# A change to a kernel

A Trainium2 kernel in raw Bass. Each change is traced through the code before it is run; then its result is given, and at the end why.

## The inputs

From the reference program:

~~~python
kernel_name = 'mk_early_fusion_d2_tok_img256_r4_729ce2'
~~~

The reference program's inputs, by name, type and shape:

~~~text
x: float32 [32, 64, 64, 3]
txt: float32 [32, 128, 64]
L0_tok_fc0_w: float32 [3, 32]
L0_tok_fc0_b: float32 [32]
L0_tok_sw0: float32 [32, 32, 20, 20]
L0_tok_cw0: float32 [32, 32]
L0_tok_cb0: float32 [32]
L0_tok_sw1: float32 [32, 32, 20, 20]
L0_tok_cw1: float32 [32, 32]
L0_tok_cb1: float32 [32]
L0_tok_sw2: float32 [32, 32, 20, 20]
L0_tok_cw2: float32 [32, 32]
L0_tok_cb2: float32 [32]
L0_tok_sw3: float32 [32, 32, 20, 20]
L0_tok_cw3: float32 [32, 32]
L0_tok_cb3: float32 [32]
L0_tok_fc1_w: float32 [32, 64]
L0_tok_fc1_b: float32 [64]
L0_tok_fc2_w: float32 [64, 1]
L0_tok_fc2_b: float32 [1]
L0_attn_W_ih: float32 [64, 64]
L0_attn_W_hh: float32 [64, 64]
L0_attn_b_ih: float32 [64]
L0_attn_b_hh: float32 [64]
L0_ffn_gate_w: float32 [64, 8]
L0_ffn_gate_b: float32 [8]
L0_ffn_w1: float32 [8, 64, 256]
L0_ffn_b1: float32 [8, 256]
L0_ffn_w2: float32 [8, 256, 64]
L0_ffn_b2: float32 [8, 64]
L1_attn_Wq: float32 [512, 64]
L1_attn_Wk: float32 [64, 64]
L1_attn_Wv: float32 [64, 64]
L1_attn_Wo: float32 [64, 512]
L1_ffn_Wq_pk: float32 [64, 512]
L1_ffn_pk_keys: float32 [2, 64, 8, 32]
L1_ffn_Wq: float32 [64, 512]
L1_ffn_keys_table: float32 [32768, 64]
L1_ffn_values_table: float32 [32768, 64]
L1_ffn_Wo: float32 [512, 64]
~~~

## The kernel

This version passes the check below. Parts that the changes do not touch are left out, as marked.

~~~python
import numpy as np
import concourse.bass as bass
from concourse import mybir
from contextlib import ExitStack
F32 = mybir.dt.float32
I32 = mybir.dt.int32
U32 = mybir.dt.uint32
ALU = mybir.AluOpType
ACT = mybir.ActivationFunctionType
AX = mybir.AxisListType
B, SIDE, WID, MODES, LAYERS = 32, 64, 32, 20, 4
Q4 = 4
GB = 1
GROUPS = B // (Q4 * GB)
POS = SIDE * SIDE
ROWQ = POS // 512
CHUNKS = MODES // Q4
KWQ = CHUNKS * MODES * 2
KWG = [(0, 4), (4, 4), (8, 4), (12, 4), (16, 2), (18, 2)]
KW2 = MODES // 2
TG = [(0, 3), (3, 3), (6, 2), (8, 2)]
TURN_AT = [0, 0, 1, 2]
F_T = ROWQ + len(KWG)
I_T = len(TG) + ROWQ
I_M = KW2 + ROWQ
T_LAYER = GB * (F_T + I_T)
M_LAYER = GB * F_T + CHUNKS + GB * I_M
M_IN = GB * ROWQ
M_GROUP = M_IN + LAYERS * M_LAYER + GB * ROWQ * 2
T_GROUP = LAYERS * T_LAYER + GB * ROWQ
CREDIT = 2
def fourier_constants():
    k, p = np.arange(MODES), np.arange(SIDE)
    ang = 2 * np.pi * np.outer(p, k) / SIDE
    cos, sin = np.cos(ang), np.sin(ang)
    f1 = np.zeros((2, SIDE, 2, MODES, 2))
    for a in range(2):
        f1[a, :, a, :, 0], f1[a, :, a, :, 1] = cos, -sin
    f2 = np.zeros((SIDE, 2, MODES, 2))
    f2[:, 0, :, 0], f2[:, 1, :, 0] = cos, sin
    f2[:, 0, :, 1], f2[:, 1, :, 1] = -sin, cos
    f2 /= SIDE
    g3 = np.zeros((2, MODES, 2, SIDE, 2, 2))
    for a in range(2):
        g3[a, :, 0, :, a, 0], g3[a, :, 1, :, a, 0] = cos.T, -sin.T
        g3[a, :, 0, :, a, 1], g3[a, :, 1, :, a, 1] = sin.T, cos.T
    twice = np.where(k == 0, 1.0, 2.0)[:, None] / SIDE
    g4 = np.zeros((2, MODES, 2, 2, SIDE))
    for a in range(2):
        g4[a, :, 0, a], g4[a, :, 1, a] = twice * cos.T, -twice * sin.T
    return [np.ascontiguousarray(x, np.float32) for x in (
        f1.reshape(128, 80), f2.reshape(128, 40), g3.reshape(80, 256), g4.reshape(80, 128))]
SEQ, D = 192, 64
PAIRS = B // 2
TOK = 2 * SEQ
NT3 = TOK // 128
E, FF, CAP = 8, 256, 960
H, TOPK, NK = 8, 16, 64
CANDIDATES = [(0, 1, 0, 8), (1, 1, 0, 4), (2, 1, 0, 2), (3, 1, 0, 2), (4, 4, 0, 1),
              (0, 1, 8, 8), (1, 1, 4, 4), (2, 1, 2, 3), (3, 1, 2, 2), (4, 1, 1, 2), (5, 3, 1, 1), (8, 8, 0, 1)]
NC20 = sum(n * m for _, n, _, m in CANDIDATES[:5])
NC50 = sum(n * m for _, n, _, m in CANDIDATES)
assert sorted((i, j) for i0, n, j0, m in CANDIDATES for i in range(i0, i0 + n) for j in range(j0, j0 + m)) == [
    (i, j) for i in range(TOPK) for j in range(TOPK) if (i + 1) * (j + 1) <= TOPK]
LOOKUPS = [(h, 4, 0, NC20) for h in (0, 4)] + [(h, 2, 8, NC50) for h in (0, 2, 4, 6)]
EPS = 1e-5
FMAX = float(np.finfo(np.float32).max)
RING = 4
FRONT = [("xT", 0, 1), ("rnn", 1, 2), ("rnn_back", 2, 1),
         ("moeT", 0, 1), ("gate", 1, 1), ("place", 1, 1), ("hidA", 2, 8), ("hidB", 3, 8), ("expert", 0, 4), ("expertB", 1, 4),
         ("attT", 0, 1), ("qkvA", 2, 5), ("qkvB", 3, 5), ("scoreA", 2, 6), ("scoreB", 3, 6),
         ("z", 0, 2), ("z2", 1, 2), ("att", 2, 1),
         ("pkT", 0, 1), ("qpkA", 2, 2), ("qpkB", 3, 2), ("simA", 2, 3), ("simB", 3, 3)]
BACK = [("kvA", 2, 3), ("kvB", 3, 3), ("q5A", 2, 4), ("q5B", 3, 4), ("vwA", 2, 3),
        ("s5A", 2, 6), ("s5B", 3, 6), ("pt0", 0, 6), ("out", 1, 6)]
def number(plan, name, k):
    at = 0
    bank = next(b for n, b, _ in plan if n == name)
    for n, b, c in plan:
        if n == name:
            return bank, at + k
        if b == bank:
            at += c
def total(plan, bank):
    return sum(c for _, b, c in plan if b == bank)
PLANS = {"front": FRONT, "back": BACK}
TOP_STEPS = 11
STEPS = {"coords": [2] * (GB * ROWQ), "forward0": [2] * F_T, "mix0": [8] + [6] * (CHUNKS - 1) + [4], "inverse0": [1.5] * KW2 + [3] * ROWQ,
         "tokens": [3.5] * (GB * ROWQ),
         "rnn": [3, 3, 3, 3, 3, 2, 2, 3], "moe": [3, 3, 3, 3, 6, 4, 4] + [3] * E + [6],
         "att": [3, 3, 3, 3, 3] + [2.5] * 5 + [3] * 6 + [4, 4], "pk": [3, 3, 3, 3, 3, 3, 3, 3, 3, 3],
         "top": [3, 3, 3, 3, 4, 4, 5, 5, 5, 5, 2] * NT3,
         "back": [3] * 3 + [2.5] * 4 + [3] * 3 + [6] * 7 + [4], "keep_x": [2], "rows": [1] * NT3 * H}
STEPS.update({s + "1": STEPS[s + "0"] for s in ("forward", "mix", "inverse")})
BACK_IN = 3
U1 = 11
def when(section, mark):
    return float(np.interp(mark, range(len(STEPS[section]) + 1), np.cumsum([0] + STEPS[section])))
def weave(engine, chains, begun):
    ends = [sum(when(s, b) - when(s, a) for s, a, b in chain) for chain in chains]
    at = [0.0] * len(chains)
    left = [list(chain) for chain in chains]
    while any(left):
        first = None
        for n, chain in enumerate(left):
            while chain:
                section, a, b = chain[0]
                if section not in begun:
                    steps = engine.get(section)
                    steps = steps() if steps else iter(())
                    begun[section] = [next(steps, None), steps]
                mark = begun[section][0]
                if mark is not None and mark < b:
                    time = (at[n] + when(section, mark) - when(section, a)) / ends[n]
                    if first is None or time < first[0]: first = (time, section)
                    break
                at[n] += when(section, b) - when(section, a)
                chain.pop(0)
        if first:
            begun[first[1]][0] = next(begun[first[1]][1], None)
def whole(*sections):
    return [(s, 0, len(STEPS[s])) for s in sections]
LAYER_0, LAYER_1 = (tuple(s + str(n) for s in ("forward", "mix", "inverse")) for n in range(2))
def a_round(begin=(), layers=True, end=(), front=True, rows=True, back=True):
    tokenizer = [[*begin, *LAYER_0, "forward1"], ["mix1", "inverse1", *end]] if layers else [[], []]
    return [[[("back", 0, BACK_IN)] if back else []],
            [whole("rnn", "moe", "att", "pk") if front else [], whole(*tokenizer[0]), [("rows", 0, U1)] if rows else []],
            [whole("top") if front else [], [("back", BACK_IN, len(STEPS["back"]))] if back else [], whole(*tokenizer[1]),
             [("rows", U1, NT3 * H)] if rows else []],
            [whole("keep_x")]]
HALF = POS // 2
def early_fusion(nc, xT, fc0, sw, cwb, fc1, fc2, f1, f2, g3, g4, txt, wrnn, brnn, gw, w1, w2, b2, wq, wk, wv, wot, wpk, keysT, wq5, wo5,
                 table, ident_in, tri_in, iota_in, eight_in, hbase_in, later_in, out):
    tok = nc.dram_tensor("tokens", (B, POS), F32, kind="Internal").ap()
    ctx = ExitStack()
    with ctx:
        sb = lambda n, s, d=F32: ctx.enter_context(nc.sbuf_tensor(n, s, d))
        sem = lambda n: ctx.enter_context(nc.semaphore(n))
        TP = [ctx.enter_context(nc.psum_tensor(f"TP{i}", [128, 512], F32)) for i in range(2)]
        MM = [ctx.enter_context(nc.psum_tensor(f"MM{i}", [128, 512], F32)) for i in range(2)]
        PB = [ctx.enter_context(nc.psum_tensor(f"PB{i}", [128, 512], F32)) for i in range(4)]
        IMG = sb("IMG", [128, GB, POS])
        U = sb("U", [128, SIDE * 2 * MODES])
        COORDS = U[0:Q4 * 3, 0:HALF]
        ROW = U[0:Q4, 0:HALF]
        SPEC = sb("SPEC", [128, GB, 2 * MODES * MODES])
        TURN = sb("TURN", [128, 2, 512])
        AREAF = sb("AREAF", [128, KW2 * 128])
        TURN3 = AREAF[0:80, :].rearrange("p (k n) -> p k n", n=128)
        FHID = AREAF[:, 0:1024].rearrange("p (a n) -> p a n", a=2)
        BYMODE = sb("BYMODE", [128, Q4 * GB, KWQ])
        SW = sb("SW", [128, 2, MODES, WID])
        CONV = sb("CONV", [128, 129])
        F1, F2, G3, G4 = (sb(n, s) for n, s in (("F1", [128, 80]), ("F2", [128, 40]), ("G3", [80, 256]), ("G4", [80, 128])))
        FW0 = sb("FW0", [Q4 * 3, 128]); FB0 = sb("FB0", [128, 1])
        FW1 = sb("FW1", [128, 2, 128]); FB1 = sb("FB1", [128, 1])
        FW2 = sb("FW2", [128, 2, 4]); FB2 = sb("FB2", [4, 1])
        WRNN = sb("WRNN", [128, D]); BRNN = sb("BRNN", [128, 2]); BSUM = sb("BSUM", [128, 1])
        GW = sb("GW", [65, E]); W1 = sb("W1E", [65, E * FF]); W2 = sb("W2E", [128, 2 * E * D]); B2 = sb("B2E", [1, E * D])
        WQ = sb("WQ", [64, H * D]); WK = sb("WK", [64, D]); WV = sb("WV", [64, D]); WOT = sb("WOT", [128, 4, D])
        WPK = sb("WPK", [64, 512]); KB = sb("KB", [128, 4, 256]); W5 = sb("W5", [128, 512]); WQ5 = W5[0:64, :]; WO5 = W5[:, :].rearrange("p (h d) -> p h d", h=H)
        ID = sb("IDB", [128, 128]); TRI = sb("TRI", [128, 128]); ONES = sb("ONES", [128, 128])
        IOTA = sb("IOTA", [128, NC50]); EIGHT = sb("EIGHT", [128, E]); HBASE = sb("HBASE", [128, H])
        LATER = sb("LATER", [128, D], I32); NEG = sb("NEG", [128, 1]); BIG = sb("BIG", [128, 2])
        AREA1 = sb("AREA1", [128, 24 * SEQ]); AREA2 = sb("AREA2", [128, H * TOK]); AREA3 = sb("AREA3", [128, 4 * TOK]); AREA4 = sb("AREA4", [128, 3 * 512])
        SEARCH = sb("SEARCH", [128, 1600])
        X = sb("XH", [128, NT3, D]); N = sb("N", [128, NT3, D]); TMP = sb("TMP", [128, NT3, D])
        ST = sb("ST", [128, 6, NT3]); RS = sb("RS", [128, 2, SEQ]); NTR = sb("NTR", [65, TOK]); NT4 = sb("NT4", [64, TOK])
        LG = sb("LG", [128, NT3, E]); LE = sb("LE", [128, NT3, E]); OH = sb("OH", [128, NT3, E]); OHS = sb("OHS", [128, E])
        G1 = sb("G1", [128, 8, NT3]); HID = AREA3[:, 0:4 * TOK].rearrange("p (s n) -> p s n", s=4); Y = sb("Y", [128, NT3, D]); YM = sb("YM", [128, NT3, D])
        QT = AREA2[0:64, :].rearrange("p (h n) -> p h n", h=H); KT = sb("KT", [64, TOK]); VC = sb("VC", [64, TOK])
        P = AREA1[:, 0:24 * SEQ].rearrange("p (r t) -> p r t", t=SEQ); NM = sb("NM", [128, 24]); DEN = sb("DEN", [128, 24]); WON = AREA3[:, 0:12 * D].rearrange("p (r d) -> p r d", d=D); Z = AREA3[0:64, 12 * D:12 * D + 3 * SEQ].rearrange("p (c t) -> p c t", c=3)
        QPK = AREA2[:, 0:4 * TOK].rearrange("p (r t) -> p r t", t=TOK); SIM = AREA1[:, 0:3072].rearrange("p (t a k) -> p t a k", t=NT3, a=2)
        SIMR = SEARCH[:, 0:1024].rearrange("p (a k) -> p a k", a=2); V16 = sb("V16", [128, 2, H, TOPK]); I16 = sb("I16", [128, 2, H, TOPK], U32); IF = sb("IF", [128, 2, H, TOPK])
        C50, CI, CR = (SEARCH[:, 400 * n:400 * n + 400].rearrange("p (h c) -> p h c", h=H) for n in range(3))
        FV = sb("FV", [128, H, TOPK]); FP = sb("FP", [128, H, TOPK], U32); PF = sb("PF", [128, H, TOPK]); EQ = SEARCH[:, 800:1600]
        FS = sb("FS", [128, H, TOPK]); S8 = sb("S8", [128, 2, H])
        IDX = sb("IDX", [128, NT3, H, TOPK], I32); WT = sb("WT", [128, NT3, H, TOPK]); XK = sb("XK", [128, NT3, D]); NT2 = sb("NT2", [128, TOK]); NTK = NT2[64:128, :]
        XC = sb("XC", [128, NT3, D]); NTC = NT2[0:64, :]
        GATH = sb("GATH", [128, RING, TOPK, 2 * D]); KV = sb("KV", [128, NT3, H, 2 * D])
        Q5 = QT; KVT = sb("KVT", [128, H, TOK]); VW = AREA3[:, :].rearrange("p (t h d) -> p t h d", t=NT3, h=H)
        P5 = AREA1[:, 3072:4608].rearrange("p (s h t) -> p s h t", s=2, h=4); NM5 = sb("NM5", [128, 2, 4]); DEN5 = sb("DEN5", [128, 2, 4]); PT = AREA4[:, :].rearrange("p (s n) -> p s n", s=3)
        OUTB = sb("OUTB", [128, NT3, D])
        full = {(k, b): sem(f"{k}_full{b}") for k in PLANS for b in range(4)}
        empt = {(k, b): sem(f"{k}_out{b}") for k in PLANS for b in range(4)}
        PER = {"x_in": 80, "normed": 4, "shifted": 1, "exped": 1, "one_hot": 1, "h_kept": 1, "maxed": 24, "masked": 12,
               "rden": 2, "shift_top": NT3, "exp_top": NT3, "kept_idx": NT3, "kept_x": 1,
               "gather_free": NT3 * H, "weighted": 1, "maxed5": 12, "scaled5": 6, "out_sb": 1, "stored": 16, "multiplied": NT3 * H}
        S = {n: sem(n) for n in PER}
        gath = [sem(f"gathered{r}") for r in range(RING)]
        const_in, zeroed = sem("weights_in"), sem("buffers_zeroed")
        coords_in = sem("coords_in"); by_mode = sem("modes_side_by_side"); by_image = sem("images_side_by_side"); sw_in = [sem("sw_in0"), sem("sw_in1")]; conv_in = sem("conv_in")
        tp_full = sem("turned"); tp_out = sem("turned_out"); mm_full = sem("multiplied_full"); mm_out = sem("multiplied_out")
        row_out = sem("tokens_stored")
        passed = {x: sem(f"{x}_passed") for x in ("PE", "DVE", "Pool")}
        block = ctx.enter_context(nc.Block())
        def fence(e):
            e.sem_inc(passed[str(e.engine).split(".")[-1]], 1)
        def event(name, it, k):
            return S[name], (it + 1) * PER[name] + k
        def filled(kind, it, name, k=0):
            b, n = number(PLANS[kind], name, k)
            return full[kind, b], (it + 1) * total(PLANS[kind], b) + n + 1
        def emptied(kind, it, name, k=0):
            b, n = number(PLANS[kind], name, k)
            return empt[kind, b], (it + 1) * total(PLANS[kind], b) + n + 1
        def free(kind, it, name, k=0):
            b, n = number(PLANS[kind], name, k)
            return empt[kind, b], (it + 1) * total(PLANS[kind], b) + n
        def bank(kind, name):
            return number(PLANS[kind], name, 0)[0]
        def credits(e, names, banks=()):
            for n in names: e.sem_inc(S[n], PER[n])
            for k, b in banks:
                e.sem_inc(full[k, b], total(PLANS[k], b)); e.sem_inc(empt[k, b], total(PLANS[k], b))
        tokv = tok.rearrange("b (h w) -> (b h) w", w=D)
        def mm_group(g): return M_GROUP * g
        def mm_layer(g, l): return M_GROUP * g + M_IN + M_LAYER * l
        def tp_layer(g, l): return T_GROUP * g + T_LAYER * l
        def mm_last(g): return M_GROUP * g + M_IN + LAYERS * M_LAYER
        def tp_last(g): return T_GROUP * g + LAYERS * T_LAYER
        def sp_coords(e, g):
            for n in range(2 * GB):
                yield ROWQ // 2 * n
                if n: e.wait_ge(mm_full, CREDIT + mm_group(g) + ROWQ // 2 * n)
                else: e.wait_ge(row_out, 16 * 2 * GB * g + 16)
                e.dma_start(COORDS, xT[bass.ds((g * GB + n // 2) * (Q4 * 3), Q4 * 3), HALF * (n % 2):HALF * (n % 2) + HALF]).then_inc(coords_in, 16)
        def sp_chunk(e, l, c):
            e.dma_start(SW[:, c % 2, :, :].rearrange("p m o -> p (m o)"), sw[bass.ds((l * CHUNKS + c) * 128, 128), :]).then_inc(sw_in[c % 2], 16)
        def sp_forward(e, g, l):
            yield 0
            e.wait_ge(mm_full, CREDIT + mm_layer(g, l))
            sp_chunk(e, l, 0)
            sp_chunk(e, l, 1)
            e.wait_ge(mm_out, CREDIT + mm_layer(g, l))
            for a in range(Q4):
                r = slice(32 * a, 32 * a + 32)
                e.dma_start(CONV[r, r], cwb[bass.ds(l * WID, WID), 0:WID]).then_inc(conv_in, 16)
                e.dma_start(CONV[r, 128:129], cwb[bass.ds(l * WID, WID), WID:WID + 1], allow_slow_non_contiguous=True).then_inc(conv_in, 16)
        def turned(e, there, done):
            for a in range(Q4):
                for b in range(Q4):
                    m, i = BYMODE[32 * a:32 * a + 32, GB * b:GB * b + GB, :], SPEC[32 * b:32 * b + 32, :, KWQ * a:KWQ * a + KWQ]
                    e.dma_start(*((m, i) if there else (i, m))).then_inc(done, 16)
        def sp_mix(e, g, l):
            yield 0
            e.wait_ge(mm_out, CREDIT + mm_layer(g, l) + GB * F_T)
            e.wait_ge(by_image, 16 * Q4 * Q4 * (g * LAYERS + l) + 16)
            turned(e, True, by_mode)
            for c in range(2, CHUNKS):
                yield c - 0.8
                e.wait_ge(mm_full, CREDIT + mm_layer(g, l) + GB * F_T + c - 1)
                sp_chunk(e, l, c)
            yield CHUNKS + 0.1
            e.wait_ge(mm_out, CREDIT + mm_layer(g, l) + GB * F_T + CHUNKS)
            turned(e, False, by_image)
        def sp_tokens(e, g):
            for n in range(2 * GB):
                yield ROWQ // 2 * (n + 1) - 0.05
                e.wait_ge(tp_out, CREDIT + tp_last(g) + ROWQ // 2 * (n + 1))
                e.dma_start(tok[bass.ds((g * GB + n // 2) * Q4, Q4), HALF * (n % 2):HALF * (n % 2) + HALF], ROW).then_inc(row_out, 16)
        def t_coords(e, g):
            for n in range(GB * ROWQ):
                yield n
                if n % (ROWQ // 2) == 0:
                    e.wait_ge(coords_in, g * (2 * GB * 16) + 16 * (n // (ROWQ // 2)) + 16)
                c = n % (ROWQ // 2)
                p = mm_slot(e, mm_group(g), n)
                fence(e)
                e.matmul(p[:, :], FW0[:, :], COORDS[:, 512 * c:512 * c + 512], start=True, stop=True).then_inc(mm_full, 1)
        def mm_slot(e, base, n):
            e.wait_ge(mm_out, CREDIT + base + n - 1)
            return MM[n % 2]
        def tp_slot(e, base, n):
            e.wait_ge(tp_out, CREDIT + base + n - 1)
            return TP[n % 2]
        def t_forward(e, g, l, q):
            tb, mb = tp_layer(g, l) + q * F_T, mm_layer(g, l) + q * F_T
            def turn(c):
                t = tp_slot(e, tb, c)
                for j in range(4):
                    m = e.transpose(t[:, 128 * j:128 * j + 128], IMG[:, q, 512 * c + 128 * j:512 * c + 128 * j + 128], ID[:, :])
                m.then_inc(tp_full, 1)
            def along_w(c):
                e.wait_ge(tp_out, CREDIT + tb + c + 1)
                p = mm_slot(e, mb, c)
                for j in range(4):
                    m = e.matmul(p[:, 80 * j:80 * j + 80], TURN[:, c % 2, 128 * j:128 * j + 128], F1[:, :], start=True, stop=True)
                m.then_inc(mm_full, 1)
            yield 0
            if q == 0:
                e.wait_ge(mm_out, CREDIT + mb)
            turn(0)
            for c in range(ROWQ):
                yield c
                if c + 1 < ROWQ: turn(c + 1)
                yield c + 0.5
                along_w(c)
            yield ROWQ
            e.wait_ge(mm_out, CREDIT + mb + ROWQ)
            Uv = U[:, :].rearrange("p (k m) -> p k m", k=MODES)
            def turn2(i):
                t = tp_slot(e, tb, ROWQ + i)
                for j in range(KWG[i][1]):
                    m = e.transpose(t[:, 128 * j:128 * j + 128], Uv[:, KWG[i][0] + j, :], ID[:, :])
                m.then_inc(tp_full, 1)
            def along_h(i):
                e.wait_ge(tp_out, CREDIT + tb + ROWQ + i + 1)
                p = mm_slot(e, mb, ROWQ + i)
                for j in range(KWG[i][1]):
                    m = e.matmul(p[:, 40 * j:40 * j + 40], TURN[:, (ROWQ + i) % 2, 128 * j:128 * j + 128], F2[:, :], start=True, stop=True)
                m.then_inc(mm_full, 1)
            turn2(0)
            for i in range(len(KWG)):
                yield ROWQ + i
                if i + 1 < len(KWG): turn2(i + 1)
                yield ROWQ + i + 0.5
                along_h(i)
        def t_mix(e, g, l):
            mb = mm_layer(g, l) + GB * F_T
            yield 0
            e.wait_ge(by_mode, 16 * Q4 * Q4 * (g * LAYERS + l + 1))
            Bv = BYMODE[:, :, :].rearrange("p q (m r) -> p q m r", r=2)
            for c in range(CHUNKS):
                yield c
                per_layer = (CHUNKS + 1 - c % 2) // 2
                e.wait_ge(sw_in[c % 2], 16 * (per_layer * (g * LAYERS + l) + c // 2 + 1))
                p = mm_slot(e, mb, c)
                fence(e)
                pv = p[:, 0:Q4 * GB * MODES * 2].rearrange("p (q m r) -> p q m r", q=Q4 * GB, r=2)
                for k in range(MODES):
                    for a in range(Q4):
                        r = slice(32 * a, 32 * a + 32)
                        m = e.matmul(pv[r, :, k, :], SW[r, c % 2, k, :], Bv[r, :, c * MODES + k, :], start=True, stop=True)
                m.then_inc(mm_full, 1)
        def t_inverse(e, g, l, q):
            tb = tp_layer(g, l) + GB * F_T + q * I_T
            mb = mm_layer(g, l) + GB * F_T + CHUNKS + q * I_M
            yield 0
            if q == 0:
                e.wait_ge(mm_out, CREDIT + mb)
            e.wait_ge(by_image, 16 * Q4 * Q4 * (g * LAYERS + l + 1) + 16)
            def turn3(i):
                k0, n = TG[i]
                t = tp_slot(e, tb, i)
                for j in range(n):
                    m = e.transpose(t[0:80, 128 * j:128 * j + 128], SPEC[:, q, 80 * (k0 + j):80 * (k0 + j) + 80], ID[:, :])
                m.then_inc(tp_full, 1)
            for i in range(KW2):
                yield i
                for gi in range(len(TG)):
                    if TURN_AT[gi] == i: turn3(gi)
                yield i + 0.6
                for gi, (k0, n) in enumerate(TG):
                    if k0 == i: e.wait_ge(tp_out, CREDIT + tb + gi + 1)
                p = mm_slot(e, mb, i)
                e.matmul(p[:, 0:256], TURN3[:, i, :], G3[:, :], start=True, stop=True).then_inc(mm_full, 1)
            yield KW2
            e.wait_ge(mm_out, CREDIT + mb + KW2)
            if q == 0:
                e.wait_ge(conv_in, (g * LAYERS + l) * 128 + 128)
            def turn4(c):
                t = tp_slot(e, tb, len(TG) + c)
                for j in range(4):
                    m = e.transpose(t[0:80, 128 * j:128 * j + 128], U[:, 80 * (4 * c + j):80 * (4 * c + j) + 80], ID[:, :])
                m.then_inc(tp_full, 1)
            def back_w(c):
                p = mm_slot(e, mb, KW2 + c)
                e.matmul(p[:, :], CONV[:, 0:128], IMG[:, q, 512 * c:512 * c + 512], start=True, stop=False, skip_group_check=True)
                e.wait_ge(tp_out, CREDIT + tb + len(TG) + c + 1)
                for j in range(4):
                    m = e.matmul(p[:, 128 * j:128 * j + 128], TURN[0:80, c % 2, 128 * j:128 * j + 128], G4[:, :], start=False, stop=True, skip_group_check=True)
                m.then_inc(mm_full, 1)
            turn4(0)
            for c in range(ROWQ):
                yield KW2 + c
                if c + 1 < ROWQ: turn4(c + 1)
                yield KW2 + c + 0.5
                back_w(c)
        def t_tokens(e, g):
            mb, tb = mm_last(g), tp_last(g)
            yield 0
            e.wait_ge(mm_out, CREDIT + mb)
            for n in range(GB * ROWQ):
                yield n
                q, c = n // ROWQ, n % ROWQ
                for pr in range(2):
                    p = mm_slot(e, mb, 2 * n + pr)
                    e.matmul(p[:, :], FW1[:, pr, :], IMG[:, q, 512 * c:512 * c + 512], start=True, stop=True).then_inc(mm_full, 1)
                t = tp_slot(e, tb, n)
                yield n + 0.7
                for pr in range(2):
                    e.wait_ge(mm_out, CREDIT + mb + 2 * n + pr + 1)
                    fence(e)
                    m = e.matmul(t[0:4, :], FW2[:, pr, :], FHID[:, pr, :], start=(pr == 0), stop=(pr == 1))
                m.then_inc(tp_full, 1)
        def evac(e, base, n, dst, src, func=ACT.Copy, **kw):
            e.wait_ge(mm_full, CREDIT + base + n + 1)
            e.activation(dst, MM[n % 2][src] if not callable(src) else src(MM[n % 2]), func, **kw).then_inc(mm_out, 1)
        def a_forward(e, g, l, q):
            mb = mm_layer(g, l) + q * F_T
            Uf = U[:, :].rearrange("p (k h r) -> p h k r", k=MODES, r=2)
            for c in range(ROWQ):
                yield c + 0.9
                evac(e, mb, c, Uf[:, 8 * c:8 * c + 8, :, :], lambda m: m[:, 0:320].rearrange("p (h k r) -> p h k r", k=MODES, r=2))
            for i, (k0, n) in enumerate(KWG):
                yield ROWQ + i + 0.9
                evac(e, mb, ROWQ + i, SPEC[:, q, 40 * k0:40 * (k0 + n)], (slice(None), slice(0, 40 * n)))
        def a_mix(e, g, l):
            mb = mm_layer(g, l) + GB * F_T
            for c in range(CHUNKS):
                yield c + 0.9
                evac(e, mb, c, BYMODE[:, :, 2 * MODES * c:2 * MODES * (c + 1)],
                     lambda m: m[:, 0:Q4 * GB * MODES * 2].rearrange("p (q m) -> p q m", q=Q4 * GB))
        def a_inverse(e, g, l, q):
            mb = mm_layer(g, l) + GB * F_T + CHUNKS + q * I_M
            Uv = U[:, :].rearrange("p (h k r) -> p k h r", k=KW2, r=4)
            for i in range(KW2):
                yield i + 0.9
                evac(e, mb, i, Uv[:, i, :, :], lambda m: m[:, 0:256].rearrange("p (h r) -> p h r", r=4))
            for c in range(ROWQ):
                yield KW2 + c + 0.9
                evac(e, mb, KW2 + c, IMG[:, q, 512 * c:512 * c + 512], (slice(None), slice(None)), ACT.Gelu, bias=CONV[:, 128:129])
        def a_coords(e, g):
            for n in range(GB * ROWQ):
                yield n + 0.5
                evac(e, mm_group(g), n, IMG[:, n // ROWQ, 512 * (n % ROWQ):512 * (n % ROWQ) + 512], (slice(None), slice(None)), ACT.Identity, bias=FB0[:, :])
        def a_tokens(e, g):
            for n in range(GB * ROWQ):
                yield n + 0.4
                for pr in range(2):
                    e.wait_ge(tp_full, CREDIT + tp_last(g) + n)
                    evac(e, mm_last(g), 2 * n + pr, FHID[:, pr, :], (slice(None), slice(None)), ACT.Gelu, bias=FB1[:, :])
        def copy(e, base, n, dst, rows, cols):
            e.wait_ge(tp_full, CREDIT + base + n + 1)
            e.tensor_copy(dst, TP[n % 2][0:rows, 0:cols]).then_inc(tp_out, 1)
        def v_forward(e, g, l, q):
            tb, mb = tp_layer(g, l) + q * F_T, mm_layer(g, l) + q * F_T
            for c in range(ROWQ):
                yield c - 0.3 if c else 0.1
                e.wait_ge(mm_full, CREDIT + mb + c - 1)
                copy(e, tb, c, TURN[:, c % 2, :], 128, 512)
            for i, (k0, n) in enumerate(KWG):
                yield ROWQ + i - 0.3 if i else ROWQ + 0.1
                e.wait_ge(mm_full, CREDIT + mb + ROWQ + i - 1)
                copy(e, tb, ROWQ + i, TURN[:, i % 2, 0:128 * n], 128, 128 * n)
        def v_inverse(e, g, l, q):
            tb = tp_layer(g, l) + GB * F_T + q * I_T
            mb = mm_layer(g, l) + GB * F_T + CHUNKS + q * I_M
            yield 0
            e.wait_ge(mm_full, CREDIT + mb - ROWQ if q else mb)
            for i, (k0, n) in enumerate(TG):
                yield TURN_AT[i] + 0.4
                copy(e, tb, i, TURN3[:, k0:k0 + n, :].rearrange("p k n -> p (k n)"), 80, 128 * n)
            for c in range(ROWQ):
                yield KW2 + c - 0.3 if c else KW2 + 0.1
                e.wait_ge(mm_full, CREDIT + mb + KW2 + c - 1)
                copy(e, tb, len(TG) + c, TURN[0:80, c % 2, :], 80, 512)
        def v_tokens(e, g):
            for n in range(GB * ROWQ):
                yield n + 0.9
                e.wait_ge(tp_full, CREDIT + tp_last(g) + n + 1)
                if n % (ROWQ // 2) == 0:
                    e.wait_ge(row_out, 16 * (2 * GB * g + n // (ROWQ // 2)) + 16)
                c = n % (ROWQ // 2)
                e.tensor_scalar(ROW[:, 512 * c:512 * c + 512], TP[n % 2][0:4, :], FB2[:, :], None, ALU.add).then_inc(tp_out, 1)
# ... lines 467 to 471 left out
            def load(d, s, **k):
                e.dma_start(d, s, **k).then_inc(const_in, 16); n[0] += 1
# ... lines 474 to 494 left out
        NLOADS = 1 + 2 + 15 + 2 + 16 + 4 + 5 * Q4 + 2
        def sp_front(e, j, g):
            yield 0
            e.wait_ge(*event("kept_x", j - 1, 1))
            e.wait_ge(row_out, 16 * 2 * GB * g + 16)
            for d, s in ((X[0:64, 0, :], tokv[bass.ds(j * 128, 64), :]), (X[64:128, 0, :], txt[bass.ds(j * 256, 64), :]),
                         (X[0:64, 1, :], txt[bass.ds(j * 256 + 64, 64), :]), (X[64:128, 1, :], tokv[bass.ds(j * 128 + 64, 64), :]),
                         (X[:, 2, :], txt[bass.ds(j * 256 + 128, 128), :])):
                e.dma_start(d, s).then_inc(S["x_in"], 16)
        def sp_back(e, i):
            yield 17.2
            e.wait_ge(*event("out_sb", i, 1))
            e.dma_start(out[bass.ds(i * TOK, TOK), :].rearrange("(t p) d -> p t d", p=128), OUTB[:, :, :]).then_inc(S["stored"], 16)
        def pool_gather(e, i):
            for u in range(NT3 * H):
                r = u % RING
                if u % H == 0: e.wait_ge(*event("kept_idx", i, u // H + 1))
                e.wait_ge(*event("gather_free", i, u + 1 - RING))
                fence(e)
                for k in range(TOPK):
                    e.indirect_dma_start(GATH[:, r, k, :], None, table, bass.IndirectOffsetOnAxis(IDX[:, u // H, u % H, k:k + 1], 0)).then_inc(gath[r], 16)
        def bc(ap, n):
            return ap.rearrange("p (t o) -> p t o", o=1).to_broadcast([ap.shape[0], ap.shape[1], n])
        def normalize(e):
            total, var, y, a, half, c = (ST[:, i, :] for i in range(6))
# ... lines 520 to 537 left out
        def v_rnn(e, j):
            yield 0
            e.wait_ge(*event("x_in", j, 80))
            fence(e)
            yield from normalize(e)
            yield 7.6
            e.wait_ge(*filled("front", j, "rnn_back"))
            e.tensor_tensor(X[:, :, :], X[:, :, :], PB[2][:, 0:192].rearrange("p (t d) -> p t d", d=D), ALU.add).then_inc(empt["front", 2], 1)
        def v_moe(e, j):
# ... lines 547 to 550 left out
            L = PB[1][:, 0:24].rearrange("p (t e) -> p t e", e=E)
            e.tensor_reduce(m, L, AX.X, ALU.max); e.drain()
            e.tensor_tensor(LG[:, :, :], L, bc(m, E), ALU.subtract).then_inc(empt["front", 1], 1)
# ... lines 554 to 569 left out
            e.tensor_tensor(LG[:, :, :], PB[1][:, 0:24].rearrange("p (t e) -> p t e", e=E), OH[:, :, :], ALU.mult).then_inc(empt["front", 1], 1)
# ... lines 571 to 597 left out
        def v_att(e, j):
            yield from normalize(e)
            for n in range(5):
                yield 5.5 + n
                e.wait_ge(*filled("front", j, "qkvB", n))
                dst = QT[:, 2 * n + 1, :] if n < 4 else VC[:, :]
                if n < 4:
                    ins = e.tensor_scalar(dst, PB[3][0:64, 0:TOK], float(1 / np.sqrt(np.float32(8))), None, ALU.mult)
                else:
                    ins = e.tensor_copy(dst, PB[3][0:64, 0:TOK])
                ins.then_inc(empt["front", 3], 1)
            def finish(b):
                e.wait_ge(*emptied("front", j, "scoreB", 3 * b + 2)); e.wait_ge(*emptied("front", j, "scoreA", 3 * b + 2))
                if b: e.wait_ge(*free("front", j, "z2", b)); e.wait_ge(*emptied("front", j, "z2", 0))
                e.reciprocal(DEN[:, 12 * b:12 * b + 12], DEN[:, 12 * b:12 * b + 12]); e.drain()
                e.tensor_tensor(WON[:, :, :].rearrange("p (a c) d -> p a c d", a=3),
                                WOT[:, :, :].rearrange("p (o c) d -> p o c d", o=1).to_broadcast([128, 3, 4, D]),
                                DEN[:, 12 * b:12 * b + 12].rearrange("p (a c o) -> p a c o", a=3, o=1).to_broadcast([128, 3, 4, D]),
                                ALU.mult).then_inc(S["rden"], 1)
            def z_out(b):
                e.wait_ge(*filled("front", j, "z", b))
                e.wait_ge(*filled("front", j, "z2", b))
                if b: e.wait_ge(*filled("front", j, "z2", b))
                e.tensor_copy(Z[:, 0:2, :].rearrange("p a b -> p (a b)"), PB[0][0:64, 0:384]).then_inc(empt["front", 0], 1)
                e.tensor_copy(Z[:, 2, :], PB[1][0:64, 0:192]).then_inc(empt["front", 1], 1)
# ... lines 623 to 626 left out
                e.tensor_reduce(NM[:, 2 * n:2 * n + 2], PB[bank("front", name)][:, 0:384].rearrange("p (a t) -> p a t", t=SEQ), AX.X, ALU.max, negate=True).then_inc(S["maxed"], 2)
# ... lines 628 to 634 left out
            yield 17.5
            e.wait_ge(*filled("front", j, "att"))
            e.tensor_tensor(X[:, :, :], X[:, :, :], PB[2][:, 0:192].rearrange("p (t d) -> p t d", d=D), ALU.add).then_inc(empt["front", 2], 1)
        def v_pk(e, j):
            yield from normalize(e)
            for n in range(2):
                yield 5.5 + n
                e.wait_ge(*filled("front", j, "qpkB", n))
                e.tensor_copy(QPK[:, 2 * n + 1, :], PB[3][:, 0:TOK]).then_inc(empt["front", 3], 1)
            for t in range(NT3):
                yield 7.5 + t
                e.wait_ge(*filled("front", j, "simB", t))
                e.tensor_copy(SIM[:, t, 1, :], PB[3][:, :]).then_inc(empt["front", 3], 1)
        def v_top(e, j):
            for t in range(NT3):
# ... lines 650 to 670 left out
                for src, dst in ((V16, C50), (IF, CI)):
                    at = 0
                    for i, n, j, m in CANDIDATES:
                        e.tensor_tensor(dst[:, :, at:at + n * m], src[:, 0, :, i:i + n].to_broadcast([128, H, m]) if n == 1 else src[:, 0, :, i:i + n],
                                        src[:, 1, :, j:j + m].to_broadcast([128, H, n]) if m == 1 and n > 1 else src[:, 1, :, j:j + m], ALU.add)
                        at += n * m
                yield TOP_STEPS * t + 5
# ... lines 678 to 708 left out
        def a_consume(e, i, u):
            yield u
            r = u % RING
            e.wait_ge(gath[r], (i * (NT3 * H // RING) + u // RING + 1) * 16 * TOPK)
            e.wait_ge(*event("kept_idx", i, u // H + 1))
            for k in range(TOPK):
                if k in (4, 8, 12): yield u + 0.03 * k
                m = e.activation(GATH[:, r, k, :], GATH[:, r, k, :], ACT.Copy, scale=WT[:, u // H, u % H, k:k + 1])
            m.then_inc(S["multiplied"], 1)
        def v_consume(e, i, u):
            yield u + 0.5
            e.wait_ge(*event("multiplied", i, u + 1))
            e.tensor_reduce(KV[:, u // H, u % H, :], GATH[:, u % RING, :, :].rearrange("p k d -> p d k"), AX.X, ALU.add).then_inc(S["gather_free"], 1)
        def v_keep_x(e, j, back, front):
            yield 0
            e.drain()
            if back:
                e.tensor_copy(XC[:, :, :], XK[:, :, :])
                e.tensor_copy(NTC[:, :], NTK[:, :])
                e.drain()
            if front:
                e.wait_ge(*emptied("front", j, "pkT"))
                e.tensor_copy(XK[:, :, :], X[:, :, :])
                e.tensor_copy(NTK[:, :], NT4[:, :])
                e.drain().then_inc(S["kept_x"], 1)
# ... lines 734 to 744 left out
                e.tensor_scalar(Q5[:, 2 * n + 1, :], PB[3][0:64, 0:TOK], D ** -0.5, None, ALU.mult).then_inc(empt["back", 3], 1)
# ... lines 746 to 765 left out
        def v_out5(e, i, nb):
            e.wait_ge(*filled("back", i, "out", nb))
            if nb == 0: e.wait_ge(*event("stored", i - 1, 16))
            p, t = slice(64 * (nb % 2), 64 * (nb % 2) + 64), nb // 2
            e.tensor_tensor(OUTB[p, t, :], XC[p, t, :], PB[1][p, 64 * t:64 * t + 64], ALU.add).then_inc(empt["back", 1], 1)
        def v_scale5(e, i, nb):
            sl, jn = nb % 2, 64 * (nb % 3 + 1)
            e.wait_ge(*emptied("back", i, "s5A", nb)); e.wait_ge(*emptied("back", i, "s5B", nb))
            e.reciprocal(DEN5[:, sl, :], DEN5[:, sl, :]); e.drain()
            e.tensor_tensor(P5[:, sl, :, 0:jn], P5[:, sl, :, 0:jn], DEN5[:, sl, :].rearrange("p (h o) -> p h o", o=1).to_broadcast([128, 4, jn]), ALU.mult).then_inc(S["scaled5"], 1)
        def kvt_out(e, n):
            t, hh = n // 2, n % 2
            dst = KVT[:, 4 * hh:4 * hh + 4, 128 * t:128 * t + 128]
            src = PB[2 + n % 2][:, :].rearrange("p (h n) -> p h n", n=128)
            return e.tensor_copy(dst, src) if n % 2 else e.activation(dst, src, ACT.Copy)
        def a_rnn(e, j):
            yield 4.4
            e.wait_ge(*filled("front", j, "xT"))
            e.activation(RS[0:64, :, :].rearrange("p a b -> p (a b)"), PB[0][0:64, 0:TOK], ACT.Copy).then_inc(empt["front", 0], 1)
            for s in range(2):
                yield 5.5 + s
                e.wait_ge(*filled("front", j, "rnn", s))
                e.activation(RS[64:128, 1 - s, :], PB[1][64:128, 0:SEQ], ACT.Tanh, bias=BSUM[64:128, :]).then_inc(empt["front", 1], 1)
        def a_moe(e, j):
# ... lines 790 to 801 left out
        def a_att(e, j):
# ... lines 803 to 805 left out
            for n in range(5):
                yield 5.5 + n
                e.wait_ge(*filled("front", j, "qkvA", n))
                e.activation(QT[:, 2 * n, :] if n < 4 else KT[:, :], PB[2][0:64, 0:TOK], ACT.Copy, scale=float(1 / np.sqrt(np.float32(8))) if n < 4 else 1.0).then_inc(empt["front", 2], 1)
            for n in range(12):
                yield 10.6 + n // 2
# ... lines 812 to 829 left out
        def a_top(e, j):
            for t in range(NT3):
                yield TOP_STEPS * t + 6.3
                e.wait_ge(*event("shift_top", j, t + 1))
                e.activation(FS[:, :, :], FS[:, :, :], ACT.Exp).then_inc(S["exp_top"], 1)
# ... lines 835 to 862 left out
        def spans(nb):
            b, jn = nb // 3, 64 * (nb % 3 + 1)
            cut = (0, 128, 192) if b == 0 else (0, 64, 192)
            out = []
            for lo, hi in zip(cut, cut[1:]):
                hi = min(hi, jn)
                if hi > lo:
                    n = SEQ * b + lo
                    out.append((lo, hi, n % 128, n // 128))
            return out
        def slot(c, p0):
            return 2 if p0 else c
        def a_pt(e, i, nb):
            e.wait_ge(*filled("back", i, "pt0", nb))
            sp = spans(nb)
            for c, (lo, hi, p0, t) in enumerate(sp):
                ins = e.activation(PT[p0:p0 + hi - lo, slot(c, p0), :], PTB[c][p0:p0 + hi - lo, :], ACT.Copy)
            ins.then_inc(empt["back", 0], 1)
        PTB = [PB[0], PB[1]]
        def t_turn(e, j, name, k):
            e.wait_ge(*event("normed", j, k))
            e.wait_ge(*free("front", j, name))
            fence(e)
            for t in range(NT3):
                m = e.transpose(PB[0][0:64, 128 * t:128 * t + 128], N[:, t, :], ID[:, :])
            m.then_inc(full["front", 0], 1)
        def t_rnn(e, j):
# ... lines 890 to 896 left out
            for s in range(2):
                yield 5 + s
                e.wait_ge(*free("front", j, "rnn", s))
                fence(e)
                e.matmul(PB[1][64:128, 0:SEQ], WRNN[:, :], RS[:, s, :], start=True, stop=True).then_inc(full["front", 1], 1)
            yield 7
            e.wait_ge(*emptied("front", j, "rnn", 1))
            e.wait_ge(*free("front", j, "rnn_back"))
            fence(e)
# ... lines 906 to 920 left out
            def hid(n):
                name = ("hidA", "hidB")[n % 2]
                e.wait_ge(*free("front", j, name, n // 2))
                fence(e)
                e.matmul(PB[2 + n % 2][:, 0:TOK], W1[:, 128 * n:128 * n + 128], NTR[:, :], start=True, stop=True).then_inc(full["front", 2 + n % 2], 1)
# ... lines 926 to 953 left out
        def t_att(e, j):
# ... lines 955 to 958 left out
            for n in range(10):
# ... lines 960 to 962 left out
                fence(e)
                w = WQ[:, 64 * n:64 * n + 64] if n < 8 else (WK, WV)[n - 8][:, :]
                e.matmul(PB[2 + n % 2][0:64, 0:TOK], w, NTR[0:64, :], start=True, stop=True).then_inc(full["front", 2 + n % 2], 1)
            yield 10
# ... lines 967 to 979 left out
            def zs(b):
                e.wait_ge(*event("rden", j, b + 1))
                e.wait_ge(*free("front", j, "z", b)); e.wait_ge(*free("front", j, "z2", b))
                fence(e)
                for jc in range(3):
                    for pp in range(3):
                        o = PB[0][0:64, 192 * jc + 64 * pp:192 * jc + 64 * pp + 64] if jc < 2 else PB[1][0:64, 64 * pp:64 * pp + 64]
                        for jj in range(4):
                            m = e.matmul(o, P[:, 12 * b + 4 * pp + jj, jc:jc + 190:3], WON[:, 4 * pp + jj, :], start=(jj == 0), stop=(jj == 3))
                    if jc == 1: m.then_inc(full["front", 0], 1)
                m.then_inc(full["front", 1], 1)
            def outs(b):
                e.wait_ge(*emptied("front", j, "z", b)); e.wait_ge(*emptied("front", j, "z2", b))
                if b == 0: e.wait_ge(*free("front", j, "att"))
                fence(e)
                for pp in range(3):
                    nb = 3 * b + pp
                    for jc in range(3):
                        m = e.matmul(PB[2][64 * (nb % 2):64 * (nb % 2) + 64, 64 * (nb // 2):64 * (nb // 2) + 64],
                                     VC[:, SEQ * b + 64 * jc:SEQ * b + 64 * jc + 64], Z[:, jc, 64 * pp:64 * pp + 64], start=(jc == 0), stop=(jc == 2))
                if b: m.then_inc(full["front", 2], 1)
# ... lines 1001 to 1034 left out
        def t_back(e, i):
# ... lines 1036 to 1063 left out
            def sims(n):
                b, ib, half = n // 6, n // 2 % 3, n % 2
                jn = 64 * (ib + 1)
                e.wait_ge(*free("back", i, ("s5A", "s5B")[half], n // 2))
                fence(e)
                for a in range(2):
                    for h2 in range(2):
                        h = 2 * (2 * half + a) + h2
                        m = e.matmul(PB[2 + half][64 * h2:64 * h2 + 64, SEQ * a:SEQ * a + jn], Q5[:, h, SEQ * b + 64 * ib:SEQ * b + 64 * ib + 64], KVT[0:64, h, SEQ * b:SEQ * b + jn], start=True, stop=True)
                m.then_inc(full["back", 2 + half], 1)
            def turnp(nb):
                e.wait_ge(*event("scaled5", i, nb + 1))
                e.wait_ge(*free("back", i, "pt0", nb)); e.wait_ge(*free("back", i, "out", nb))
                fence(e)
                for c, (lo, hi, p0, t) in enumerate(spans(nb)):
                    for hp in range(4):
                        o = PTB[c][p0:p0 + hi - lo, 128 * hp:128 * hp + 128]
                        m = (e.matmul(o, P5[:, nb % 2, hp, lo:hi], ID[:, :], start=True, stop=True) if p0
                             else e.transpose(o, P5[:, nb % 2, hp, lo:hi], ID[:, :]))
                m.then_inc(full["back", 0], 1)
            def outs(nb):
                e.wait_ge(*emptied("back", i, "pt0", nb))
                if nb == 0: e.wait_ge(*emptied("back", i, "vwA", 2))
                fence(e)
                o = PB[1][64 * (nb % 2):64 * (nb % 2) + 64, 64 * (nb // 2):64 * (nb // 2) + 64]
                sp = spans(nb)
                for h in range(H):
                    for c, (lo, hi, p0, t) in enumerate(sp):
                        m = e.matmul(o, PT[0:p0 + hi - lo, slot(c, p0), 64 * h:64 * h + 64], VW[0:p0 + hi - lo, t, h, :],
                                     start=(h == 0 and c == 0), stop=(h == H - 1 and c == len(sp) - 1))
                m.then_inc(full["back", 1], 1)
# ... lines 1095 to 1104 left out
        def rounds(e, sections):
            def run(windows, i, g, l):
                engine, begun = sections(e, i - 1, i, i + 1, g, l), {}
                for chains in windows:
                    weave(engine, chains, begun)
            run([[whole("coords")]], 0, 0, None)
            with e.Fori(0, LAYERS // 2) as l:
                run([[whole(*LAYER_0, *LAYER_1)]], 0, 0, 2 * l)
            run([[whole("tokens")]], 0, 0, None)
            run(a_round(begin=("coords",), rows=False, back=False), -1, 1, 0)
            run(a_round(end=("tokens",), back=False), 0, 1, 2)
            with e.Fori(1, GROUPS - 1) as g:
                run(a_round(begin=("coords",)), 2 * g - 1, g + 1, 0)
                run(a_round(end=("tokens",)), 2 * g, g + 1, 2)
            with e.Fori(2 * GROUPS - 3, PAIRS - 1) as i:
                run(a_round(layers=False), i, GROUPS, None)
            run(a_round(layers=False, front=False), PAIRS - 1, None, None)
            run([[whole("back")]], PAIRS, None, None)
        def units(consume, e, i):
            def steps():
                for u in range(NT3 * H): yield from consume(e, i, u)
            return steps
        def QUEUE(e, k, i, j, g, l):
            return {"coords": lambda: sp_coords(e, g), "forward0": lambda: sp_forward(e, g, l), "forward1": lambda: sp_forward(e, g, l + 1), "mix0": lambda: sp_mix(e, g, l), "mix1": lambda: sp_mix(e, g, l + 1),
                    "tokens": lambda: sp_tokens(e, g), "rnn": lambda: sp_front(e, j, g), "back": lambda: sp_back(e, k)}
        def TENSOR(e, k, i, j, g, l):
            return {"coords": lambda: t_coords(e, g), "forward0": lambda: t_forward(e, g, l, 0), "forward1": lambda: t_forward(e, g, l + 1, 0),
                    "mix0": lambda: t_mix(e, g, l), "mix1": lambda: t_mix(e, g, l + 1), "inverse0": lambda: t_inverse(e, g, l, 0), "inverse1": lambda: t_inverse(e, g, l + 1, 0),
                    "tokens": lambda: t_tokens(e, g), "rnn": lambda: t_rnn(e, j), "moe": lambda: t_moe(e, j), "att": lambda: t_att(e, j),
                    "pk": lambda: t_pk(e, j), "back": lambda: t_back(e, k)}
        def SCALAR(e, k, i, j, g, l):
            return {"coords": lambda: a_coords(e, g), "forward0": lambda: a_forward(e, g, l, 0), "forward1": lambda: a_forward(e, g, l + 1, 0),
                    "mix0": lambda: a_mix(e, g, l), "mix1": lambda: a_mix(e, g, l + 1), "inverse0": lambda: a_inverse(e, g, l, 0), "inverse1": lambda: a_inverse(e, g, l + 1, 0),
                    "tokens": lambda: a_tokens(e, g), "rnn": lambda: a_rnn(e, j), "moe": lambda: a_moe(e, j), "att": lambda: a_att(e, j),
                    "pk": lambda: a_pk(e, j), "top": lambda: a_top(e, j), "back": lambda: a_back(e, k),
                    "rows": units(a_consume, e, i)}
        def VECTOR(e, k, i, j, g, l):
            return {"forward0": lambda: v_forward(e, g, l, 0), "forward1": lambda: v_forward(e, g, l + 1, 0),
                    "inverse0": lambda: v_inverse(e, g, l, 0), "inverse1": lambda: v_inverse(e, g, l + 1, 0),
                    "tokens": lambda: v_tokens(e, g), "rnn": lambda: v_rnn(e, j), "moe": lambda: v_moe(e, j), "att": lambda: v_att(e, j),
                    "pk": lambda: v_pk(e, j), "top": lambda: v_top(e, j), "back": lambda: v_back(e, k), "keep_x": lambda: v_keep_x(e, j, not isinstance(i, int) or i >= 0, not isinstance(i, int) or i < PAIRS - 1),
                    "rows": units(v_consume, e, i)}
        @block.sync
        def _(e):
            sp_setup(e)
            rounds(e, QUEUE)
            e.wait_ge(*event("stored", PAIRS - 1, 16))
        @block.gpsimd
        def _(e):
            def before(e):
                for t in (KB, ONES, RS, OHS, AREA4, FW0, FW1, FW2, CONV):
                    e.memset(t[:], 1.0 if t is ONES else 0.0).then_inc(zeroed, 1)
            before(e)
            with e.Fori(0, PAIRS) as i:
                pool_gather(e, i)
        @block.vector
        def _(e):
            def before(e):
                credits(e, ["normed", "shifted", "one_hot", "maxed", "rden", "shift_top", "kept_idx", "kept_x", "gather_free", "weighted", "maxed5", "scaled5", "out_sb"],
                        [(k, b) for k in PLANS for b in range(4)])
                e.sem_inc(tp_out, CREDIT); e.sem_inc(tp_full, CREDIT)
                e.memset(NTR[64:65, :], 1.0); e.memset(NEG[:, :], -FMAX); e.memset(BIG[:, 0:1], 1e4); e.memset(BIG[:, 1:2], -1e4)
                e.wait_ge(const_in, 16 * NLOADS)
                e.tensor_tensor(BSUM[64:128, :], BRNN[64:128, 0:1], BRNN[64:128, 1:2], ALU.add)
                e.drain().then_inc(zeroed, 1)
            before(e)
            rounds(e, VECTOR)
        @block.scalar
        def _(e):
            def before(e):
                credits(e, ["exped", "exp_top", "multiplied"])
                e.sem_inc(mm_out, CREDIT); e.sem_inc(mm_full, CREDIT)
                e.wait_ge(const_in, 16 * NLOADS); e.wait_ge(zeroed, 10)
            before(e)
            rounds(e, SCALAR)
        @block.tensor
        def _(e):
            def before(e):
                e.wait_ge(const_in, 16 * NLOADS); e.wait_ge(zeroed, 10)
            before(e)
            rounds(e, TENSOR)
def layouts(inputs):
    g = {n: np.asarray(a) for n, a in inputs.items()}
    return [
        g["x"].transpose(0, 3, 1, 2).reshape(B * 3, POS),
        np.concatenate([g["L0_tok_fc0_w"], g["L0_tok_fc0_b"][None]], 0),
        np.stack([g[f"L0_tok_sw{n}"] for n in range(LAYERS)]).reshape(LAYERS, WID, WID, MODES, Q4, CHUNKS)
          .transpose(0, 5, 4, 1, 3, 2).reshape(LAYERS * CHUNKS * 128, MODES * WID),
        np.concatenate([np.concatenate([g[f"L0_tok_cw{n}"].T, g[f"L0_tok_cb{n}"][:, None]], 1) for n in range(LAYERS)], 0),
        np.concatenate([g["L0_tok_fc1_w"], g["L0_tok_fc1_b"][None]], 0),
# ... lines 1195 to 1212 left out
def shape_constants():
    row = np.arange(128)
    every = lambda v: np.tile(np.asarray(v, np.float32), (128, 1))
    return [
        np.eye(128, dtype=np.float32),
        np.triu(np.ones((128, 128), np.float32)),
        every(np.arange(NC50)),
        every(E - np.arange(E)),
        every(NK * NK * np.arange(H)),
        (np.arange(D)[None, :] > (row % D)[:, None]).astype(np.int32),
    ]
_NAMES = ["xT", "fc0", "sw", "cwb", "fc1", "fc2", "f1", "f2", "g3", "g4", "txt", "wrnn", "brnn", "gw", "w1", "w2", "b2", "wq", "wk", "wv",
          "wot", "wpk", "keysT", "wq5", "wo5", "table", "ident", "tri", "iota", "eight", "hbase", "later"]
def kernel(**inputs):
# ... lines 1227 to 1230 left out
    for name, a in zip(_NAMES, layouts(inputs)):
        a = np.ascontiguousarray(a)
        arrays[f"in_{name}"] = a
        args.append(nc.dram_tensor(f"in_{name}", a.shape, mybir.dt.from_np(a.dtype), kind="ExternalInput").ap())
    args.append(nc.dram_tensor("out", (B * SEQ, D), F32, kind="ExternalOutput").ap())
    early_fusion(nc, *args)
    r = _run(nc, [arrays], core_ids=[0])
    return r.results[0]["out"].reshape(B, SEQ, D)
~~~

## The check

Each version is built for the chip and then run in the instruction-level simulator with its race detector on. The run must end, and the outputs must be finite and agree with the reference within bounds. A version can fail by a data race, a semaphore race, a deadlock, NaN or inf, wrong values, a read of memory that it has not written, or a refusal by the build. The simulator fills memory that was never written with NaN and refuses most reads of bytes that still belong to an earlier tile.

## Change 1, to the kernel above

~~~diff
--- before.py
+++ after.py
@@ -85,12 +85,12 @@
     return sum(c for _, b, c in plan if b == bank)
 PLANS = {"front": FRONT, "back": BACK}
 TOP_STEPS = 11
-STEPS = {"coords": [2] * (GB * ROWQ), "forward0": [2] * F_T, "mix0": [8] + [6] * (CHUNKS - 1) + [4], "inverse0": [1.5] * KW2 + [3] * ROWQ,
+STEPS = {"coords": [2.2] * (GB * ROWQ), "forward0": [1.7] * F_T, "mix0": [18] + [5.3] * (CHUNKS - 1) + [13], "inverse0": [1.4] * KW2 + [2.2] * ROWQ,
          "tokens": [3.5] * (GB * ROWQ),
-         "rnn": [3, 3, 3, 3, 3, 2, 2, 3], "moe": [3, 3, 3, 3, 6, 4, 4] + [3] * E + [6],
-         "att": [3, 3, 3, 3, 3] + [2.5] * 5 + [3] * 6 + [4, 4], "pk": [3, 3, 3, 3, 3, 3, 3, 3, 3, 3],
-         "top": [3, 3, 3, 3, 4, 4, 5, 5, 5, 5, 2] * NT3,
-         "back": [3] * 3 + [2.5] * 4 + [3] * 3 + [6] * 7 + [4], "keep_x": [2], "rows": [1] * NT3 * H}
+         "rnn": [4, 3, 2.5, 2.5, 1.2, 1.2, 1.2, 1.2], "moe": [2, 2.5, 2.5, 2.5, 3, 3, 2] + [5.5] * E + [6],
+         "att": [2, 2.5, 2.5, 2.5, 1.5] + [3] * 5 + [3.3] * 6 + [5, 5], "pk": [2, 2.5, 2.5, 2.5, 1.5, 2.5, 2.5, 2.7, 2.7, 2.7],
+         "top": [3, 3, 3, 3, 4, 4, 4, 4, 4, 4, 2] * NT3,
+         "back": [3.5] * 3 + [2.6] * 4 + [2.2] * 3 + [7] * 7 + [4], "keep_x": [2], "rows": [1] * NT3 * H, "hold": [1]}
 STEPS.update({s + "1": STEPS[s + "0"] for s in ("forward", "mix", "inverse")})
 BACK_IN = 3
 U1 = 11
@@ -123,8 +123,9 @@
 LAYER_0, LAYER_1 = (tuple(s + str(n) for s in ("forward", "mix", "inverse")) for n in range(2))
 def a_round(begin=(), layers=True, end=(), front=True, rows=True, back=True):
     tokenizer = [[*begin, *LAYER_0, "forward1"], ["mix1", "inverse1", *end]] if layers else [[], []]
-    return [[[("back", 0, BACK_IN)] if back else []],
-            [whole("rnn", "moe", "att", "pk") if front else [], whole(*tokenizer[0]), [("rows", 0, U1)] if rows else []],
+    turned = [("back", 0, BACK_IN)] if back else []
+    return ([] if front else [[turned]]) + [
+            [turned + whole("rnn", "moe", "att", "pk") if front else [], whole(*tokenizer[0]), whole("hold") + [("rows", 0, U1)] if rows else []],
             [whole("top") if front else [], [("back", BACK_IN, len(STEPS["back"]))] if back else [], whole(*tokenizer[1]),
              [("rows", U1, NT3 * H)] if rows else []],
             [whole("keep_x")]]
@@ -318,7 +319,7 @@
                 along_h(i)
         def t_mix(e, g, l):
             mb = mm_layer(g, l) + GB * F_T
-            yield 0
+            yield 0.7
             e.wait_ge(by_mode, 16 * Q4 * Q4 * (g * LAYERS + l + 1))
             Bv = BYMODE[:, :, :].rearrange("p q (m r) -> p q m r", r=2)
             for c in range(CHUNKS):
~~~

### Trace

1. Hunks, in order.
 - `STEPS`: new durations for coords, forward0, mix0, inverse0, rnn, moe, att, pk, top and back, plus a new section `"hold": [1]`. This touches only the per-engine merge order in `weave`; no buffer, bank or semaphore count.
 - `a_round`: the separate window `("back", 0, BACK_IN)` becomes the head of the front chain. `whole("hold")` heads the rows chain. With `front=False` the separate window remains. Concerned: KV, KVT, PB[2], PB[3], GATH and the DVE, PE and Activation orders.
 - `t_mix`: first mark 0 becomes 0.7. Concerned: `by_mode`, MM slots, SW, BYMODE.

2. List lengths matter, because `whole` uses `len(STEPS[s])` and the marks index them. coords has 8. forward0 has F_T = 8+6 = 14. mix0 has 1+4+1 = 6, as before. inverse0 has 10+8 = 18. rnn has 8 (4, 3, 2.5, 2.5 and four of 1.2). moe has 7+8+1 = 16. att has 5+5+6+2 = 18. pk has 10. top has 33. back has 3+4+3+7+1 = 18. All are unchanged, so no mark falls off a section. `STEPS.update` still derives the "1" variants.

3. Does `hold` break `weave`? No engine dictionary has it, so `engine.get` gives None, `steps` becomes `iter(())` and the mark is None. The loop then runs `at[n] += when("hold",1) - when("hold",0)`, which is 1, and pops it. `ends` for the chain is 1+11 = 12. Row steps therefore start at time 1/12 = 0.083 on every engine.

4. Does the conditional expression parse as needed? `turned + whole(...) if front else []` is `(turned + whole(...)) if front else []`. With front true, back 0..3 is issued once, ahead of rnn. With front false, `[[turned]]` is one window with one chain, then the front chain is empty, so back 0..3 is again issued once. With `back=False`, `turned` is empty. An empty chain has `ends` 0, but the division is reached only for a chain with a mark. The local list does not collide with the nested function `turned`. No step is lost or doubled.

5. Does the rows chain overwrite KV while PE still transposes the previous pair's KV? `v_consume` writes `KV[:, u // H, u % H, :]` with only a wait on `multiplied`. The former window boundary gave the order on DVE.
 - The first-window front chain now sums to back 10.5, rnn 16.8, moe 67.5, att 55.8, pk 24.1: 174.7. All back marks below 3 fall before 10.5/174.7 = 0.060.
 - `v_consume` for u=0 has mark 0.5, so its time is 1.5/12 = 0.125. For u=5 it is 0.542, for u=10 it is 0.958.
 - So DVE still issues every back step below mark 3 before the first KV write. `kvt_out` puts odd n on DVE, and n=5 is the last turn. The waits in `v_back` and the transposes in `t_back` are left out, but each step they place below mark 3 keeps its precedence over the rows. The Trainium skill on TensorE states that matmuls complete in program order, so a wait for the last kvB fill also covers the earlier turns.
 The hold supplies the margin: without it the u=0 reduce would sit at 0.5/11 = 0.045, before the end of the turns.

6. Can front matmuls land in PB[2] or PB[3] before the KV turns are evacuated? `free("front", ...)` counts only front evacuations, so it does not give this order. Back 0..3 precedes rnn in one chain, and a chain is issued strictly in list order on PE, Activation and DVE. The first front use of PB[2] is `rnn_back`, behind `emptied("front", j, "rnn", 1)`, an Activation increment issued after its even `kvt_out` calls. Before that, PE waits in `t_turn` on `normed` for a later front step, behind the odd copies on DVE. The relation is the old one. Tokenizer work, now mixed with the turns, uses TP and MM and writes U, IMG, TURN, SPEC, BYMODE, SW, CONV and AREAF, disjoint from KV and KVT.

7. Does the new merge deadlock? All engines compute the same time for a given section and mark, and `when` is increasing, so within one chain a dependency whose producer mark is earlier stays earlier under any positive durations.
 - Coords: PE n=3 at mark 3, then SP's second load at mark 4 waits for 4 fills; PE n=4 comes after SP at the same mark on another queue.
 - Forward: PE issues turn(c+1) at c, DVE copies c at c-0.3, PE along_w at c+0.5, Activation at c+0.9.
 - Tokens: Activation at n+0.4 needs the tp_full from n-0.3; PE at n+0.7 needs that Activation step.
 - Rows: Pool gather u needs `gather_free` up to u-3, from DVE at u-3.5; Activation takes u at u. Pool is not woven and `kept_idx` comes from the previous round.
 - SP's x loads move from time 0 to 0.060; their `kept_x` and `row_out` producers belong to earlier rounds.
 No cycle appears.

8. Does `yield 0.7` disorder the mix? After it the loop yields 0 for c=0. `weave` does not sort marks within a section; mark 0 only gives an earlier time and is taken next. Chunk 0 is issued at about 0.7, Activation evacuates at 0.9, and PE chunk 1 is at 1. SP chunk 2 at 1.2 waits for one more mm_full, from chunk 0. The last SP turn at 5.1 follows Activation at 4.9 and precedes inverse at 6. The `by_mode` wait still stands before the first BYMODE read.

9. Could `v_top` of the next pair overwrite IDX or WT too soon after the new top durations? Its writing lines are left out, as are any waits there. In window 2 the chain is 13 units and top is 114. Tile 1: u=15 reduces at 4.5/13 = 0.346, while late tile-1 steps lie near 0.6. Tile 2: u=23 reduces at 12.5/13 = 0.962. That time falls at local step 9.40 of tile 2 now, against 9.43 before (126 total). Tile 0 rows are all in window 1. The relative order is practically what it was.

10. Weighing: the counts, banks and semaphore targets are untouched. The riskiest access is the `v_consume` write of KV against the previous pair's transposes. It is closed by `whole("hold") + [("rows", 0, U1)]`, 0.125 against 0.060, on the in-order DVE queue. The remaining risk is in marks of left-out sections. The forecast is a pass.

Verdict before the run: it passes the check (chance of passing: 88 in 100).

### Result

The version passed the check.

## Why change 1 passed

A near version failed with a data race:

~~~text
RaceCondition: Single-core race (core 0)
WRITE(KV) without proper synchronization with prior op READ(KV) which is PE instruction #26873, but this WRITE is only synchronized with PE instructions through #26872.
Prior Instruction I-27531 :  PE Matmult out=[dt.float32@PB2_set:[[512, 128], [1, 128]]] in=[dt.float32@IDB_set:[[128, 128], [1, 128]], dt.float32@KV_set:[[3072, 128], [1, 128]]] start_tensor_calc=True stop_tensor_calc=True is_transpose=True tile_size=(128, 128) tile_position=(0, 0) 
[cut]
~~~

From that version to this one:

~~~diff
--- before.py
+++ after.py
@@ -124,6 +124,7 @@
 def a_round(begin=(), layers=True, end=(), front=True, rows=True, back=True):
     tokenizer = [[*begin, *LAYER_0, "forward1"], ["mix1", "inverse1", *end]] if layers else [[], []]
-    return [[([("back", 0, BACK_IN)] if back else []) + whole("rnn", "moe", "att", "pk") if front else [("back", 0, BACK_IN)],
-             whole(*tokenizer[0]), whole("hold") + [("rows", 0, U1)] if rows else []],
+    turned = [("back", 0, BACK_IN)] if back else []
+    return ([] if front else [[turned]]) + [
+            [turned + whole("rnn", "moe", "att", "pk") if front else [], whole(*tokenizer[0]), whole("hold") + [("rows", 0, U1)] if rows else []],
             [whole("top") if front else [], [("back", BACK_IN, len(STEPS["back"]))] if back else [], whole(*tokenizer[1]),
              [("rows", U1, NT3 * H)] if rows else []],
~~~

`v_consume` writes `KV[:, u // H, u % H, :]` after waiting only on `multiplied`. The order against PE's transposes of the previous pair's KV therefore comes from where `weave` places DVE's steps and the waits in them.

In rounds with both a front and a back, `turned` heads a chain of 174.7 units. Its 10.5 units end at 0.060, while the first reduce, behind `hold`, stands at 1.5/12 = 0.125.

The one call with `front=False` has no such chain. `return ([] if front else [[turned]]) + [` gives it a separate earlier window, so every back step below mark 3 is issued before any row.

The near version put `[("back", 0, BACK_IN)]` beside the rows in one window. That chain is 10.5 units alone and fills the whole interval 0 to 1, so 0.125 falls at back mark 0.375. DVE could then reduce into KV with most turns outstanding.

The message shows this: WRITE(KV) is ordered with PE only through #26872, and the unordered read is #26873, a transpose of `KV_set` into `PB2_set`. The message names neither the writer nor the round. In the printed code only `v_consume` writes KV, and the two versions build the same windows except when `front` is false, so the fault lies in that round. The deciding rule comes from the code's merge arithmetic and the detector's message.

The trace in hindsight. The forecast was right. Step 5 decided it for rounds with a front; 174.7, 0.060, 0.125 and 0.045 all recount. Step 10 is incomplete: it credits `hold` alone, "0.125 against 0.060", which does not cover the `front=False` round. Step 4 saw `[[turned]]` there but only counted that the steps were issued once, and never tied the window to the KV write. Steps 5, 6 and 9 rested partly on left-out lines of `v_back`, `t_back` and `v_top`. The pass settles, for the simulator, the doubts about KV, IDX and WT and about deadlock; the chip was not run.

To carry over. When a merge scheduler places steps by their fraction of a chain, recompute both sides of each order that no semaphore holds for every flag combination, since a chain that loses its long tail moves its steps later.
